# A change to a kernel

A Trainium2 kernel in Tile. Each change is traced through the code before it is run; then its result is given, and at the end why.

## The inputs

The reference program's inputs, by name, type and shape:

~~~text
x: float32 [32, 128, 128]
ctx_1024: float32 [32, 128, 128]
L0_attn_w_in: float32 [384, 128]
L0_attn_b_in: float32 [384]
L0_attn_w_out: float32 [128, 128]
L0_attn_b_out: float32 [128]
L0_xattn_wq: float32 [1024, 128]
L0_xattn_wk: float32 [1024, 128]
L0_xattn_wv: float32 [1024, 128]
L0_xattn_wo: float32 [128, 1024]
L0_ffn_up: float32 [8, 256, 128]
L0_ffn_gate: float32 [8, 256, 128]
L0_ffn_down: float32 [8, 128, 256]
L0_ffn_router: float32 [8, 128]
L0_ffn_w_up_s: float32 [256, 128]
L0_ffn_w_gate_s: float32 [256, 128]
L0_ffn_w_down_s: float32 [128, 256]
~~~

## The kernel

This version passes the check below.

~~~python
from contextlib import ExitStack
import concourse.bass as bass
import concourse.tile as tile
from concourse import mybir
from concourse._compat import with_exitstack
from concourse.masks import make_identity
F32 = mybir.dt.float32
BF16 = mybir.dt.bfloat16
AF = mybir.ActivationFunctionType
ALU = mybir.AluOpType
AX = mybir.AxisListType
PSUM = bass.MemoryType.PSUM
P = 128
B = 32
T = 128
D = 128
NH = 16
NG = 4
HD1 = 8
HD2 = 64
E2 = NH * HD2
WINDOW = 32
NE = 8
FF = 256
CB = 4
NCH = B // CB
CT = CB * T
EPS = 1e-5
NEG = -1e30
@with_exitstack
def decoder_kernel(
    ctx: ExitStack,
    tc: tile.TileContext,
    x: bass.AP,
    ctxT: bass.AP,
    wq1: bass.AP,
    wk1: bass.AP,
    wv1: bass.AP,
    bqk1: bass.AP,
    bv1: bass.AP,
    wo1: bass.AP,
    bo1: bass.AP,
    wq2: bass.AP,
    wk2: bass.AP,
    wv2: bass.AP,
    wo2: bass.AP,
    rope: bass.AP,
    up: bass.AP,
    gate: bass.AP,
    down: bass.AP,
    router: bass.AP,
    up_s: bass.AP,
    gate_s: bass.AP,
    down_s: bass.AP,
    out: bass.AP,
):
    nc = tc.nc
    const = ctx.enter_context(tc.tile_pool(name="const", bufs=1))
    big = ctx.enter_context(tc.tile_pool(name="big", bufs=2))
    work = ctx.enter_context(tc.tile_pool(name="work", bufs=3))
    small = ctx.enter_context(tc.tile_pool(name="small", bufs=4))
    ps_s = ctx.enter_context(tc.tile_pool(name="ps_s", bufs=2, space=PSUM))
    ps_t = ctx.enter_context(tc.tile_pool(name="ps_t", bufs=2, space=PSUM))
    ps_p = ctx.enter_context(tc.tile_pool(name="ps_p", bufs=2, space=PSUM))
    ps_o = ctx.enter_context(tc.tile_pool(name="ps_o", bufs=2, space=PSUM))
    x_all = const.tile([P, B, D], F32, name="x_all")
    ctx_sb = const.tile([P, B, T], F32, name="ctx_sb")
    def load(src, shape, name, eng):
        t = const.tile(shape, F32, name=name)
        eng.dma_start(out=t, in_=src)
        return t
    def load_experts():
        w = {}
        for tag, key, shape, own, shared in (
            ("q", "gate", [P, NE + 1, FF], gate, gate_s),
            ("k", "up", [P, NE + 1, FF], up, up_s),
            ("v", "down", [P, NE + 1, FF // P, D], down, down_s),
        ):
            w[key] = big.tile(shape, F32, tag=tag, name=f"{key}_sb")
            nc.sync.dma_start(out=w[key][:, NE], in_=shared)
            nc.sync.dma_start(out=w[key][:, :NE], in_=own)
        return w
    def load_x(c):
        bs = slice(c * CB, (c + 1) * CB)
        nc.sync.dma_start(out=x_all[:, bs, :], in_=x[bs].rearrange("b t d -> t b d"))
    load_x(0)
    wq1_sb = load(wq1, [P, NG, P], "wq1_sb", nc.scalar)
    wk1_sb = load(wk1, [P, NG, P], "wk1_sb", nc.scalar)
    bqk1_sb = load(bqk1, [P, 2, NG], "bqk1_sb", nc.scalar)
    wv1_sb = load(wv1, [P, D], "wv1_sb", nc.scalar)
    bv1_sb = load(bv1.partition_broadcast(P), [P, D], "bv1_sb", nc.scalar)
    bo1_sb = load(bo1.partition_broadcast(P), [P, D], "bo1_sb", nc.scalar)
    wo1_sb = load(wo1, [P, D], "wo1_sb", nc.scalar)
    for c in range(1, NCH):
        load_x(c)
    rope_sb = load(rope, [P, 4, T], "rope_sb", nc.sync)
    wq2_sb = load(wq2, [P, NG, 2, P], "wq2_sb", nc.sync)
    wk2_sb = load(wk2, [P, NG, 2, P], "wk2_sb", nc.sync)
    wv2_sb = load(wv2, [P, E2], "wv2_sb", nc.sync)
    ctx_flat = ctx_sb.rearrange("d b t -> d (b t)")
    for c in range(NCH):
        cs = slice(c * CT, (c + 1) * CT)
        nc.sync.dma_start(out=ctx_flat[:, cs], in_=ctxT[:, cs])
    wo2_sb = load(wo2, [P, E2 // P, D], "wo2_sb", nc.sync)
    router_sb = load(router, [P, NE], "router_sb", nc.sync)
    ident = const.tile([P, P], F32, name="ident")
    make_identity(nc, ident)
    ident_h = const.tile([P, P], BF16, name="ident_h")
    nc.vector.tensor_copy(ident_h, ident)
    mask = const.tile([P, NG, T], BF16, name="mask")
    nc.gpsimd.memset(mask, 0.0)
    nc.gpsimd.affine_select(
        out=mask, in_=mask, compare_op=ALU.is_ge, fill=NEG,
        base=0, pattern=[[0, NG], [-1, T]], channel_multiplier=1,
    )
    nc.gpsimd.affine_select(
        out=mask, in_=mask, compare_op=ALU.is_ge, fill=NEG,
        base=WINDOW, pattern=[[0, NG], [1, T]], channel_multiplier=-1,
    )
    mhalf = const.tile([P, CB], F32, name="mhalf")
    nc.gpsimd.memset(mhalf, -0.5)
    rank = const.tile([P, NE], F32, name="rank")
    for e in range(NE):
        nc.gpsimd.memset(rank[:, e : e + 1], float(NE - e))
    def bank(pool, name):
        return pool.tile([P, 512], F32, tag="bank", name=name)
    def layernorm(c, name):
        stats = small.tile([P, CB, 6], F32, tag="stats", name=f"stats_{name}")
        mv = small.tile([P, CB, 2], F32, tag="mv", name=f"mv_{name}")
        for i in range(CB):
            nc.vector.bn_stats(out=stats[:, i, :], in_=x_all[:, c * CB + i, :])
            nc.vector.bn_aggr(out=mv[:, i, :], in_=stats[:, i, :])
        ve = small.tile([P, CB], F32, tag="ve", name=f"ve_{name}")
        nc.gpsimd.tensor_scalar(
            ve, mv[:, :, 1:2].rearrange("p b o -> p (b o)"), EPS, None, ALU.add
        )
        rstd = small.tile([P, CB], F32, tag="rstd", name=f"rstd_{name}")
        nc.gpsimd.tensor_tensor(rstd, ve, mhalf, ALU.pow)
        xn = work.tile([P, CB, D], F32, tag="xn", name=f"xn_{name}", bufs=2)
        for i in range(CB):
            nc.vector.tensor_scalar(
                xn[:, i, :], x_all[:, c * CB + i, :], mv[:, i, 0:1], rstd[:, i : i + 1],
                ALU.subtract, ALU.mult,
            )
        pt = bank(ps_p, f"pxn_{name}")
        for i in range(CB):
            nc.tensor.transpose(pt[:, i * T : (i + 1) * T], xn[:, i, :], ident)
        xnT = big.tile([P, CT], F32, tag="xnT", name=f"xnT_{name}")
        nc.scalar.copy(xnT, pt)
        return xn, xnT
    def prep_self(c):
        name = f"s{c}"
        st = {}
        def norm():
            xn, st["xnT"] = layernorm(c, name)
            xs = x_all[:, c * CB : (c + 1) * CB, :]
            nc.gpsimd.tensor_tensor(xs, xs, xn, ALU.add)
            nc.gpsimd.tensor_tensor(
                xs, xs, bo1_sb[:, None, :].to_broadcast([P, CB, D]), ALU.add
            )
            st["q"] = big.tile([P, NG, CT], F32, tag="q", name=f"q1_{name}")
            st["k"] = big.tile([P, NG, CT], F32, tag="k", name=f"k1_{name}")
        def project(which, g):
            w, scale = ((wq1_sb, HD1**-0.5), (wk1_sb, 1.0))[which]
            pp = bank(ps_p, f"pqk_{name}_{which}_{g}")
            nc.tensor.matmul(pp, w[:, g, :], st["xnT"], start=True, stop=True)
            nc.vector.tensor_scalar(
                st["qk"[which]][:, g, :], pp, bqk1_sb[:, which, g : g + 1], scale,
                ALU.add, ALU.mult,
            )
        def values():
            pp = bank(ps_p, f"pv_{name}")
            for i in range(CB):
                nc.tensor.matmul(
                    pp[:, i * D : (i + 1) * D], st["xnT"][:, i * T : (i + 1) * T], wv1_sb,
                    start=True, stop=True,
                )
            st["v"] = big.tile([P, CB, D], F32, tag="v", name=f"v1_{name}")
            nc.vector.tensor_tensor(
                st["v"], pp.rearrange("p (b d) -> p b d", b=CB),
                bv1_sb[:, None, :].to_broadcast([P, CB, D]), ALU.add,
            )
        pieces = [norm]
        for g in range(NG):
            for which in range(2):
                pieces.append(lambda which=which, g=g: project(which, g))
        pieces.append(values)
        return st, pieces
    def prep_cross(c):
        name = f"c{c}"
        st = {}
        cs = slice(c * CT, (c + 1) * CT)
        def norm():
            _, st["xnT"] = layernorm(c, name)
            st["q"] = big.tile([P, NG, 2, CT], F32, tag="q", name=f"q2_{name}")
            st["k"] = big.tile([P, NG, 2, CT], F32, tag="k", name=f"k2_{name}")
            st["v"] = big.tile([P, CB, E2], F32, tag="v", name=f"v2_{name}")
        def rotate(which, g):
            w, src = ((wq2_sb, st["xnT"]), (wk2_sb, ctx_flat[:, cs]))[which]
            pe = bank(ps_p, f"pe_{name}_{which}_{g}")
            nc.tensor.matmul(pe, w[:, g, 0, :], src, start=True, stop=True)
            po = bank(ps_p, f"po_{name}_{which}_{g}")
            nc.tensor.matmul(po, w[:, g, 1, :], src, start=True, stop=True)
            cos = rope_sb[:, 2 * which, None, :].to_broadcast([P, CB, T])
            sin = rope_sb[:, 2 * which + 1, None, :].to_broadcast([P, CB, T])
            dst = st["qk"[which]]
            ev, od = (
                dst[:, g, m, :].rearrange("p (b t) -> p b t", b=CB) for m in range(2)
            )
            pe, po = (p.rearrange("p (b t) -> p b t", b=CB) for p in (pe, po))
            t0, t1 = (
                work.tile(
                    [P, CB, T], F32, tag=f"rope{m}", name=f"rope{m}_{name}_{which}_{g}", bufs=2
                )
                for m in range(2)
            )
            nc.vector.tensor_tensor(ev, pe, cos, ALU.mult)
            nc.vector.tensor_tensor(od, pe, sin, ALU.mult)
            nc.vector.tensor_tensor(t0, po, sin, ALU.mult)
            nc.vector.tensor_tensor(t1, po, cos, ALU.mult)
            nc.gpsimd.tensor_tensor(ev, ev, t0, ALU.subtract)
            nc.gpsimd.tensor_tensor(od, od, t1, ALU.add)
        def values(i):
            for half in range(2):
                hs = slice(half * 512, (half + 1) * 512)
                pp = bank(ps_p, f"pv_{name}_{i}_{half}")
                nc.tensor.matmul(
                    pp, ctx_sb[:, c * CB + i, :], wv2_sb[:, hs], start=True, stop=True
                )
                nc.scalar.copy(st["v"][:, i, hs], pp)
        pieces = [norm]
        for g in range(NG):
            for which in (1, 0):
                pieces.append(lambda which=which, g=g: rotate(which, g))
        for i in range(CB):
            pieces.append(lambda i=i: values(i))
        return st, pieces
    class Unit:
        def __init__(self, kind, c, i, r, st, owner):
            self.kind, self.c, self.i, self.r, self.st = kind, c, i, r, st
            self.b = c * CB + i
            self.own = owner
            self.name = f"{kind}{self.b}_{r}"
        def scores(self):
            rows = slice(32 * self.r, 32 * self.r + 32)
            cols = slice(self.i * T, (self.i + 1) * T)
            q, k = self.st["q"], self.st["k"]
            ps = bank(ps_s, f"s_{self.name}")
            if self.kind == "self":
                for g in range(NG):
                    nc.tensor.matmul(
                        ps[:, g * T : (g + 1) * T], q[rows, g, cols], k[rows, g, cols],
                        start=True, stop=True,
                    )
            else:
                nc.tensor.matmul(
                    ps, ident_h, mask.rearrange("p g t -> p (g t)"), start=True, stop=False
                )
                for g in range(NG):
                    for par in range(2):
                        nc.tensor.matmul(
                            ps[:, g * T : (g + 1) * T],
                            q[rows, g, par, cols], k[rows, g, par, cols],
                            start=False, stop=(g == NG - 1 and par == 1),
                        )
            nm = small.tile([P, NG], F32, tag="nm", name=f"nm_{self.name}")
            nc.vector.tensor_reduce(
                nm, ps.rearrange("p (g t) -> p g t", g=NG), AX.X, ALU.max, negate=True
            )
            self.p = work.tile([P, NG, T], F32, tag="p", name=f"p_{self.name}")
            if self.r == 0:
                self.own["sum"] = small.tile(
                    [P, NG, NG], F32, tag="sum", name=f"sum_{self.name}"
                )
            for g in range(NG):
                nc.scalar.activation(
                    self.p[:, g, :], ps[:, g * T : (g + 1) * T], AF.Exp,
                    bias=nm[:, g : g + 1], accum_out=self.own["sum"][:, self.r, g : g + 1],
                )
        def transposes(self):
            pt = bank(ps_t, f"t_{self.name}")
            for g in range(NG):
                nc.tensor.transpose(pt[:, g * T : (g + 1) * T], self.p[:, g, :], ident)
            self.pT = work.tile([P, NG, T], F32, tag="pT", name=f"pT_{self.name}")
            flat = self.pT.rearrange("p g t -> p (g t)")
            if self.kind == "self" or self.r % 2:
                nc.vector.tensor_copy(flat, pt)
            else:
                nc.scalar.copy(flat, pt)
        def mix(self):
            v, own = self.st["v"], self.own
            if self.kind == "self":
                if self.r == 0:
                    own["o"] = bank(ps_o, f"o_{self.name}")
                for g in range(NG):
                    hs = slice((NG * g + self.r) * HD1, (NG * g + self.r + 1) * HD1)
                    nc.tensor.matmul(
                        own["o"][:, hs], self.pT[:, g, :], v[:, self.i, hs],
                        start=True, stop=True,
                    )
                if self.r == NG - 1:
                    rs = small.tile([P, NG, NG], F32, tag="rs", name=f"rs_{self.name}")
                    nc.vector.reciprocal(rs, own["sum"])
                    own["ctx"] = work.tile([P, D], F32, tag="ctx1", name=f"ctx_{self.name}")
                    nc.vector.tensor_tensor(
                        own["ctx"].rearrange("p (g r d) -> p g r d", g=NG, r=NG),
                        own["o"][:, :D].rearrange("p (g r d) -> p g r d", g=NG, r=NG),
                        rs.rearrange("p r g -> p g r")[:, :, :, None].to_broadcast(
                            [P, NG, NG, HD1]
                        ),
                        ALU.mult,
                    )
            else:
                po = bank(ps_o, f"o_{self.name}")
                for g in range(NG):
                    h = NG * g + self.r
                    nc.tensor.matmul(
                        po[:, g * HD2 : (g + 1) * HD2], self.pT[:, g, :],
                        v[:, self.i, h * HD2 : (h + 1) * HD2], start=True, stop=True,
                    )
                if self.r == 0:
                    own["ctx"] = work.tile([P, E2], F32, tag="h", name=f"ctx_{self.name}")
                rs = small.tile([P, NG], F32, tag="rs", name=f"rs_{self.name}")
                nc.vector.reciprocal(rs, own["sum"][:, self.r, :])
                nc.vector.tensor_tensor(
                    own["ctx"].rearrange("p (g r d) -> p g r d", g=NG, r=NG)[:, :, self.r, :],
                    po[:, : NG * HD2].rearrange("p (g d) -> p g d", g=NG),
                    rs[:, :, None].to_broadcast([P, NG, HD2]), ALU.mult,
                )
        def turn(self):
            own = self.own
            n = 1 if self.kind == "self" else E2 // P
            own["ctxT"] = work.tile(
                [P, n, T], F32, tag=f"ctxT{n}", name=f"ctxT_{self.name}", bufs=2
            )
            for j0 in range(0, n, NG):
                w = min(NG, n - j0)
                pt = bank(ps_t, f"ct_{self.name}_{j0}")
                for j in range(w):
                    nc.tensor.transpose(
                        pt[:, j * T : (j + 1) * T], own["ctx"][:, (j0 + j) * P : (j0 + j + 1) * P],
                        ident,
                    )
                nc.scalar.copy(
                    own["ctxT"][:, j0 : j0 + w, :].rearrange("p j t -> p (j t)"), pt[:, : w * T]
                )
        def project(self):
            own = self.own
            po = bank(ps_o, f"y_{self.name}")
            if self.kind == "self":
                nc.tensor.matmul(po[:, :D], own["ctxT"][:, 0, :], wo1_sb, start=True, stop=True)
            else:
                n = E2 // P
                for j in range(n):
                    nc.tensor.matmul(
                        po[:, :D], own["ctxT"][:, j, :], wo2_sb[:, j, :],
                        start=(j == 0), stop=(j == n - 1),
                    )
            xs = x_all[:, self.b, :]
            nc.vector.tensor_tensor(xs, po[:, :D], xs, ALU.add)
    chunks = [("self", c) for c in range(NCH)] + [("cross", c) for c in range(NCH)]
    prep = {"self": prep_self, "cross": prep_cross}
    ready = [prep[kind](c) for kind, c in chunks[:1]]
    for piece in ready[0][1]:
        piece()
    units = []
    n_units = CB * NG
    def stage(n):
        if n < len(units):
            units[n].scores()
        if 0 <= n - 1 < len(units):
            units[n - 1].transposes()
        if 0 <= n - 2 < len(units):
            units[n - 2].mix()
        if 0 <= n - 3 < len(units) and units[n - 3].r == NG - 1:
            units[n - 3].turn()
        if 0 <= n - 4 < len(units) and units[n - 4].r == NG - 1:
            units[n - 4].project()
    n = 0
    w = None
    for at, (kind, c) in enumerate(chunks):
        st, _ = ready[at]
        pieces = []
        if at + 1 == len(chunks):
            w = load_experts()
        if at + 1 < len(chunks):
            nxt = prep[chunks[at + 1][0]](chunks[at + 1][1])
            ready.append(nxt)
            pieces = list(nxt[1])
        for i in range(CB):
            own = {}
            for r in range(NG):
                units.append(Unit(kind, c, i, r, st, own))
                stage(n)
                n += 1
                if i * NG + r >= n_units - len(pieces) - 1 and pieces:
                    pieces.pop(0)()
        while pieces:
            pieces.pop(0)()
    for _ in range(5):
        stage(n)
        n += 1
    def moe_norm(c):
        name = f"f{c}"
        _, xnT = layernorm(c, name)
        pl = bank(ps_t, f"pl_{name}")
        for i in range(CB):
            nc.tensor.matmul(
                pl[:, i * NE : (i + 1) * NE], xnT[:, i * T : (i + 1) * T], router_sb,
                start=True, stop=True,
            )
        lg = pl[:, : CB * NE].rearrange("p (b e) -> p b e", b=CB)
        top = small.tile([P, CB], F32, tag="top", name=f"top_{name}")
        nc.vector.tensor_reduce(top, lg, AX.X, ALU.max)
        eq = small.tile([P, CB, NE], F32, tag="eq", name=f"eq_{name}")
        nc.vector.tensor_tensor(eq, lg, top[:, :, None].to_broadcast([P, CB, NE]), ALU.is_equal)
        nc.vector.tensor_tensor(
            eq, eq, rank[:, None, :].to_broadcast([P, CB, NE]), ALU.mult
        )
        first = small.tile([P, CB], F32, tag="first", name=f"first_{name}")
        nc.vector.tensor_reduce(first, eq, AX.X, ALU.max)
        oh = small.tile([P, CB, NE], F32, tag="oh", name=f"oh_{name}")
        nc.vector.tensor_tensor(
            oh, eq, first[:, :, None].to_broadcast([P, CB, NE]), ALU.is_equal
        )
        return xnT, oh
    def hidden(c, e, xnT):
        h = work.tile([P, FF // P, CT], F32, tag="h", name=f"h_{c}_{e}")
        for f in range(FF // P):
            fs = slice(f * P, (f + 1) * P)
            pg = bank(ps_s, f"pg_{c}_{e}_{f}")
            nc.tensor.matmul(pg, w["gate"][:, e, fs], xnT, start=True, stop=True)
            pu = bank(ps_p, f"pu_{c}_{e}_{f}")
            nc.tensor.matmul(pu, w["up"][:, e, fs], xnT, start=True, stop=True)
            sg = work.tile([P, CT], F32, tag="p", name=f"sg_{c}_{e}_{f}")
            nc.scalar.activation(sg, pg, AF.Silu)
            nc.vector.tensor_tensor(h[:, f, :], pu, sg, ALU.mult)
        return h
    def combine(c, e, h, oh):
        py = bank(ps_o, f"py_{c}_{e}")
        for i in range(CB):
            for f in range(FF // P):
                nc.tensor.matmul(
                    py[:, i * D : (i + 1) * D], h[:, f, i * T : (i + 1) * T], w["down"][:, e, f, :],
                    start=(f == 0), stop=(f == FF // P - 1),
                )
        xs = x_all[:, c * CB : (c + 1) * CB, :]
        if e == NE:
            nc.vector.tensor_tensor(xs, py.rearrange("p (b d) -> p b d", b=CB), xs, ALU.add)
        else:
            for i in range(CB):
                nc.vector.scalar_tensor_tensor(
                    xs[:, i, :], py[:, i * D : (i + 1) * D], oh[:, i, e : e + 1], xs[:, i, :],
                    ALU.mult, ALU.add,
                )
        if e == NE - 1:
            bs = slice(c * CB, (c + 1) * CB)
            nc.sync.dma_start(out=out[bs].rearrange("b t d -> t b d"), in_=xs)
    order = [NE, *range(NE)]
    state = moe_norm(0)
    waiting = None
    for c in range(NCH):
        xnT, oh = state
        for n, e in enumerate(order):
            h = hidden(c, e, xnT)
            if waiting is not None:
                combine(*waiting)
            waiting = (c, e, h, oh)
            if n == len(order) - 3 and c + 1 < NCH:
                state = moe_norm(c + 1)
    combine(*waiting)
def _arranged(v):
    import numpy as np
    v = {k: np.asarray(a) for k, a in v.items()}
    f = np.float32
    def heads(w):
        padded = np.zeros((D, NG, NG, 32), f)
        padded[..., :HD1] = w.T.reshape(D, NG, NG, HD1)
        return padded.reshape(D, NG, P)
    def pairs(w):
        return w.reshape(NG, NG, HD2 // 2, 2, D).transpose(4, 0, 3, 1, 2).reshape(D, NG, 2, P)
    w_in, b_in = v["L0_attn_w_in"], v["L0_attn_b_in"]
    bqk = np.zeros((NG, 32, 2, NG), f)
    bqk[:, :HD1] = b_in[: 2 * D].reshape(2, NG, NG, HD1).transpose(2, 3, 0, 1)
    freqs = (1.0 / f(10000.0) ** (np.arange(0, HD2, 2, dtype=f) / f(HD2))).astype(f)
    ang = (np.arange(T, dtype=f)[:, None] * freqs[None, :]).astype(f)
    cos, sin = (np.tile(t(ang).astype(f).T, (NG, 1)) for t in (np.cos, np.sin))
    scale = f(HD2**-0.5)
    down, down_s = v["L0_ffn_down"], v["L0_ffn_w_down_s"]
    arrays = {
        "x": v["x"],
        "ctxT": v["ctx_1024"].reshape(B * T, D).T,
        "wq1": heads(w_in[:D]),
        "wk1": heads(w_in[D : 2 * D]),
        "wv1": w_in[2 * D :].T,
        "bqk1": bqk.reshape(P, 2, NG),
        "bv1": b_in[2 * D :],
        "wo1": v["L0_attn_w_out"].T,
        "bo1": v["L0_attn_b_out"],
        "wq2": pairs(v["L0_xattn_wq"]),
        "wk2": pairs(v["L0_xattn_wk"]),
        "wv2": v["L0_xattn_wv"].T,
        "wo2": v["L0_xattn_wo"].T.reshape(E2 // P, P, D).transpose(1, 0, 2),
        "rope": np.stack([cos * scale, sin * scale, cos, sin], axis=1),
        "up": v["L0_ffn_up"].transpose(2, 0, 1),
        "gate": v["L0_ffn_gate"].transpose(2, 0, 1),
        "down": down.transpose(2, 0, 1).reshape(FF // P, P, NE, D).transpose(1, 2, 0, 3),
        "router": v["L0_ffn_router"].T,
        "up_s": v["L0_ffn_w_up_s"].T,
        "gate_s": v["L0_ffn_w_gate_s"].T,
        "down_s": down_s.T.reshape(FF // P, P, D).transpose(1, 0, 2),
    }
    return {k: np.ascontiguousarray(a) for k, a in arrays.items()}
def kernel(**inputs):
    import concourse.bacc as bacc
    from concourse.bass_utils import run_bass_kernel_spmd
    nc = bacc.Bacc("TRN2", target_bir_lowering=False, num_devices=1)
    arrays, args = {}, []
    for name, a in _arranged(inputs).items():
        arrays[f"in_{name}_dram"] = a
        args.append(
            nc.dram_tensor(
                f"in_{name}_dram", a.shape, mybir.dt.from_np(a.dtype), kind="ExternalInput"
            ).ap()
        )
    args.append(nc.dram_tensor("out_0_dram", (B, T, D), F32, kind="ExternalOutput").ap())
    with tile.TileContext(nc) as tc:
        decoder_kernel(tc, *args)
    r = run_bass_kernel_spmd(nc, [arrays], core_ids=[0])
    return r.results[0]["out_0_dram"]
~~~

## The check

Each version is built for the chip and then run in the instruction-level simulator with its race detector on. The run must end, and the outputs must be finite and agree with the reference within bounds. A version can fail by a data race, a semaphore race, a deadlock, NaN or inf, wrong values, a read of memory that it has not written, or a refusal by the build. The simulator fills memory that was never written with NaN and refuses most reads of bytes that still belong to an earlier tile. Tile gives a tile its slot at its first write; tiles of one tag take their slots in the order in which the code first writes them, while other ready work may be reordered; a deadlock over slots is found when the kernel is built. The race detector takes semaphore waits and drains, with what follows from them, as order. Queue order serves between TensorE's matmuls and transposes, except in the row-tile case below; on another engine it does not order a compute instruction's write after an earlier compute instruction's read, whatever the distance. It also counts as data races, when nothing orders them, two engines on one PSUM bank and 32-partition quadrant, reads included; two matmuls from different row tiles of one tiling mode into one bank and quadrant; and two Pool instructions in which different Q7 cores both read or both write the same 16 partitions, the cores being counted from each operand's start partition. A wait on an engine's compute instruction covers its earlier compute instructions. Most reads of SBUF or PSUM bytes last written under another tensor's name are refused, padding included.

## Change 1, to the kernel above

~~~diff
--- before.py
+++ after.py
@@ -6,6 +6,7 @@
 from concourse.masks import make_identity
 F32 = mybir.dt.float32
 BF16 = mybir.dt.bfloat16
+I32 = mybir.dt.int32
 AF = mybir.ActivationFunctionType
 ALU = mybir.AluOpType
 AX = mybir.AxisListType
@@ -46,12 +47,9 @@
     wo2: bass.AP,
     rope: bass.AP,
     up: bass.AP,
-    gate: bass.AP,
     down: bass.AP,
+    shared_e: bass.AP,
     router: bass.AP,
-    up_s: bass.AP,
-    gate_s: bass.AP,
-    down_s: bass.AP,
     out: bass.AP,
 ):
     nc = tc.nc
@@ -70,16 +68,15 @@
         eng.dma_start(out=t, in_=src)
         return t
     def load_experts():
-        w = {}
-        for tag, key, shape, own, shared in (
-            ("q", "gate", [P, NE + 1, FF], gate, gate_s),
-            ("k", "up", [P, NE + 1, FF], up, up_s),
-            ("v", "down", [P, NE + 1, FF // P, D], down, down_s),
-        ):
-            w[key] = big.tile(shape, F32, tag=tag, name=f"{key}_sb")
-            nc.sync.dma_start(out=w[key][:, NE], in_=shared)
-            nc.sync.dma_start(out=w[key][:, :NE], in_=own)
-        return w
+        w_up = big.tile([P, NE, 2, FF], F32, tag="q", name="up_sb")
+        nc.sync.dma_start(out=w_up, in_=up)
+        w_down = big.tile([P, NE, FF // P, D], F32, tag="v", name="down_sb")
+        nc.sync.dma_start(out=w_down, in_=down)
+        s_all = big.tile([P, 2 * FF + FF // P * D], F32, tag="k", name="shared_sb")
+        nc.sync.dma_start(out=s_all, in_=shared_e)
+        s_up = s_all[:, : 2 * FF].rearrange("p (w f) -> p w f", w=2)
+        s_down = s_all[:, 2 * FF :].rearrange("p (f d) -> p f d", f=FF // P)
+        return w_up, w_down, s_up, s_down
     def load_x(c):
         bs = slice(c * CB, (c + 1) * CB)
         nc.sync.dma_start(out=x_all[:, bs, :], in_=x[bs].rearrange("b t d -> t b d"))
@@ -319,7 +316,7 @@
                         v[:, self.i, h * HD2 : (h + 1) * HD2], start=True, stop=True,
                     )
                 if self.r == 0:
-                    own["ctx"] = work.tile([P, E2], F32, tag="h", name=f"ctx_{self.name}")
+                    own["ctx"] = work.tile([P, E2], F32, tag="h", name=f"ctx_{self.name}", bufs=2)
                 rs = small.tile([P, NG], F32, tag="rs", name=f"rs_{self.name}")
                 nc.vector.reciprocal(rs, own["sum"][:, self.r, :])
                 nc.vector.tensor_tensor(
@@ -377,12 +374,11 @@
         if 0 <= n - 4 < len(units) and units[n - 4].r == NG - 1:
             units[n - 4].project()
     n = 0
-    w = None
     for at, (kind, c) in enumerate(chunks):
         st, _ = ready[at]
         pieces = []
         if at + 1 == len(chunks):
-            w = load_experts()
+            w_up, w_down, s_up, s_down = load_experts()
         if at + 1 < len(chunks):
             nxt = prep[chunks[at + 1][0]](chunks[at + 1][1])
             ready.append(nxt)
@@ -400,9 +396,28 @@
     for _ in range(5):
         stage(n)
         n += 1
-    def moe_norm(c):
+    NBLK = B * T // P + NE - 1
+    ROWS = NE * B * T + NBLK * P
+    dram = ctx.enter_context(tc.tile_pool(name="dram", bufs=1, space=bass.MemoryType.DRAM))
+    rows_in = dram.tile([ROWS, D], F32, name="rows_in")
+    rows_out = dram.tile([ROWS, D], F32, name="rows_out")
+    place = const.tile([P, B], I32, name="place")
+    seen = const.tile([P, NE], F32, name="seen")
+    nc.gpsimd.memset(seen, 0.0)
+    earlier = const.tile([P, P], F32, name="earlier")
+    nc.gpsimd.memset(earlier, 1.0)
+    nc.gpsimd.affine_select(
+        out=earlier, in_=earlier, compare_op=ALU.is_gt, fill=0.0,
+        base=0, pattern=[[1, P]], channel_multiplier=-1,
+    )
+    first_row = const.tile([P, NE], F32, name="first_row")
+    for e in range(NE):
+        nc.gpsimd.memset(first_row[:, e : e + 1], float(e * B * T))
+    all_ones = const.tile([P, P], F32, name="all_ones")
+    nc.gpsimd.memset(all_ones, 1.0)
+    def route(c):
         name = f"f{c}"
-        _, xnT = layernorm(c, name)
+        xn, xnT = layernorm(c, name)
         pl = bank(ps_t, f"pl_{name}")
         for i in range(CB):
             nc.tensor.matmul(
@@ -423,52 +438,139 @@
         nc.vector.tensor_tensor(
             oh, eq, first[:, :, None].to_broadcast([P, CB, NE]), ALU.is_equal
         )
-        return xnT, oh
-    def hidden(c, e, xnT):
-        h = work.tile([P, FF // P, CT], F32, tag="h", name=f"h_{c}_{e}")
+        before = small.tile([P, CB, NE], F32, tag="before", name=f"before_{name}")
+        nc.gpsimd.tensor_copy(before[:, 0, :], seen)
+        for i in range(1, CB):
+            nc.gpsimd.tensor_tensor(before[:, i, :], before[:, i - 1, :], oh[:, i - 1, :], ALU.add)
+        nc.gpsimd.tensor_tensor(seen, before[:, CB - 1, :], oh[:, CB - 1, :], ALU.add)
+        pr = bank(ps_t, f"pr_{name}")
+        nc.tensor.matmul(
+            pr[:, : CB * NE], earlier, oh.rearrange("p b e -> p (b e)"), start=True, stop=False
+        )
+        nc.tensor.matmul(
+            pr[:, : CB * NE], all_ones, before.rearrange("p b e -> p (b e)"), start=False, stop=True
+        )
+        row = small.tile([P, CB, NE], F32, tag="row", name=f"row_{name}")
+        nc.vector.tensor_tensor(
+            row, pr[:, : CB * NE].rearrange("p (b e) -> p b e", b=CB),
+            first_row[:, None, :].to_broadcast([P, CB, NE]), ALU.add,
+        )
+        nc.vector.tensor_tensor(row, row, oh, ALU.mult)
+        at = small.tile([P, CB], F32, tag="at", name=f"at_{name}")
+        nc.vector.tensor_reduce(at, row, AX.X, ALU.add)
+        nc.vector.tensor_copy(place[:, c * CB : (c + 1) * CB], at)
+        for i in range(CB):
+            b = c * CB + i
+            nc.gpsimd.indirect_dma_start(
+                out=rows_in, out_offset=bass.IndirectOffsetOnAxis(place[:, b : b + 1], 0),
+                in_=xn[:, i, :], in_offset=None,
+            )
+        return xnT
+    def shared(c, xnT):
+        h = work.tile([P, FF // P, CT], F32, tag="h", name=f"h_{c}", bufs=2)
         for f in range(FF // P):
             fs = slice(f * P, (f + 1) * P)
-            pg = bank(ps_s, f"pg_{c}_{e}_{f}")
-            nc.tensor.matmul(pg, w["gate"][:, e, fs], xnT, start=True, stop=True)
-            pu = bank(ps_p, f"pu_{c}_{e}_{f}")
-            nc.tensor.matmul(pu, w["up"][:, e, fs], xnT, start=True, stop=True)
-            sg = work.tile([P, CT], F32, tag="p", name=f"sg_{c}_{e}_{f}")
+            pg = bank(ps_s, f"pg_{c}_{f}")
+            nc.tensor.matmul(pg, s_up[:, 0, fs], xnT, start=True, stop=True)
+            pu = bank(ps_p, f"pu_{c}_{f}")
+            nc.tensor.matmul(pu, s_up[:, 1, fs], xnT, start=True, stop=True)
+            sg = work.tile([P, CT], F32, tag="p", name=f"sg_{c}_{f}")
             nc.scalar.activation(sg, pg, AF.Silu)
             nc.vector.tensor_tensor(h[:, f, :], pu, sg, ALU.mult)
-        return h
-    def combine(c, e, h, oh):
-        py = bank(ps_o, f"py_{c}_{e}")
+        py = bank(ps_o, f"py_{c}")
         for i in range(CB):
             for f in range(FF // P):
                 nc.tensor.matmul(
-                    py[:, i * D : (i + 1) * D], h[:, f, i * T : (i + 1) * T], w["down"][:, e, f, :],
+                    py[:, i * D : (i + 1) * D], h[:, f, i * T : (i + 1) * T], s_down[:, f, :],
                     start=(f == 0), stop=(f == FF // P - 1),
                 )
         xs = x_all[:, c * CB : (c + 1) * CB, :]
-        if e == NE:
-            nc.vector.tensor_tensor(xs, py.rearrange("p (b d) -> p b d", b=CB), xs, ALU.add)
-        else:
-            for i in range(CB):
-                nc.vector.scalar_tensor_tensor(
-                    xs[:, i, :], py[:, i * D : (i + 1) * D], oh[:, i, e : e + 1], xs[:, i, :],
-                    ALU.mult, ALU.add,
-                )
-        if e == NE - 1:
-            bs = slice(c * CB, (c + 1) * CB)
-            nc.sync.dma_start(out=out[bs].rearrange("b t d -> t b d"), in_=xs)
-    order = [NE, *range(NE)]
-    state = moe_norm(0)
-    waiting = None
+        nc.vector.tensor_tensor(xs, py.rearrange("p (b d) -> p b d", b=CB), xs, ALU.add)
     for c in range(NCH):
-        xnT, oh = state
-        for n, e in enumerate(order):
-            h = hidden(c, e, xnT)
-            if waiting is not None:
-                combine(*waiting)
-            waiting = (c, e, h, oh)
-            if n == len(order) - 3 and c + 1 < NCH:
-                state = moe_norm(c + 1)
-    combine(*waiting)
+        shared(c, route(c))
+    blocks = const.tile([1, 2, NBLK], I32, name="blocks")
+    pc = bank(ps_t, "pc")
+    nc.tensor.matmul(pc[:, :NE], all_ones, seen, start=True, stop=True)
+    step = small.tile([1, B], F32, name="step", bufs=1)
+    nc.gpsimd.iota(step, pattern=[[P, B]], base=0, channel_multiplier=0,
+                   allow_small_or_imprecise_dtypes=True)
+    over = work.tile([1, NE, B], F32, tag="ctxT8", name="over", bufs=2)
+    nc.vector.tensor_tensor(
+        over, pc[:1, :NE, None].to_broadcast([1, NE, B]),
+        step[:, None, :].to_broadcast([1, NE, B]), ALU.is_gt,
+    )
+    need = small.tile([1, NE], F32, name="need", bufs=1)
+    nc.vector.tensor_reduce(need, over, AX.X, ALU.add)
+    last = small.tile([1, NE], F32, name="last", bufs=1)
+    nc.vector.tensor_copy(last, need)
+    for e in range(1, NE):
+        nc.vector.tensor_tensor(
+            last[:, e : e + 1], last[:, e - 1 : e], need[:, e : e + 1], ALU.add
+        )
+    number = small.tile([1, NBLK], F32, name="number", bufs=1)
+    nc.gpsimd.iota(number, pattern=[[1, NBLK]], base=0, channel_multiplier=0,
+                   allow_small_or_imprecise_dtypes=True)
+    past = work.tile([1, NBLK, NE], F32, tag="ctxT8", name="past", bufs=2)
+    nc.vector.tensor_tensor(
+        past, number[:, :, None].to_broadcast([1, NBLK, NE]),
+        last[:, None, :].to_broadcast([1, NBLK, NE]), ALU.is_ge,
+    )
+    expert = small.tile([1, NBLK], F32, name="expert", bufs=1)
+    nc.vector.tensor_reduce(expert, past, AX.X, ALU.add)
+    nc.vector.tensor_tensor(past, past, need[:, None, :].to_broadcast([1, NBLK, NE]), ALU.mult)
+    start = small.tile([1, NBLK], F32, name="start", bufs=1)
+    nc.vector.tensor_reduce(start, past, AX.X, ALU.add)
+    nc.vector.tensor_tensor(start, number, start, ALU.subtract)
+    nc.vector.tensor_scalar(start, start, float(P), None, ALU.mult)
+    used = small.tile([1, NBLK], F32, name="used", bufs=1)
+    nc.vector.tensor_scalar(used, expert, float(NE - 1), None, ALU.min)
+    nc.vector.tensor_copy(blocks[:, 0, :], used)
+    nc.vector.tensor_scalar(expert, expert, float(B * T), None, ALU.mult)
+    nc.vector.tensor_tensor(start, start, expert, ALU.add)
+    nc.vector.tensor_copy(blocks[:, 1, :], start)
+    for n in range(NBLK):
+        row = nc.sync.value_load(blocks[:, 1, n : n + 1], min_val=0, max_val=ROWS - P)
+        e = nc.tensor.value_load(blocks[:, 0, n : n + 1], min_val=0, max_val=NE - 1)
+        xb = work.tile([P, D], F32, tag="rope0", name=f"xb_{n}", bufs=2)
+        nc.sync.dma_start(out=xb, in_=rows_in[bass.ds(row, P), :])
+        pt = bank(ps_t, f"xbt_{n}")
+        nc.tensor.transpose(pt[:, :P], xb, ident)
+        xbT = work.tile([P, P], F32, tag="rope1", name=f"xbT_{n}", bufs=2)
+        nc.vector.tensor_copy(xbT, pt[:, :P])
+        pu = bank(ps_s, f"pu_{n}")
+        nc.tensor.matmul(
+            pu, xbT, w_up[:, bass.ds(e, 1)].rearrange("p o u f -> p (o u f)"), start=True, stop=True
+        )
+        sg = work.tile([P, FF], F32, tag="p", name=f"sg_{n}")
+        nc.scalar.activation(sg, pu[:, :FF], AF.Silu)
+        h = work.tile([P, FF], F32, tag="pT", name=f"hb_{n}")
+        nc.vector.tensor_tensor(h, pu[:, FF:], sg, ALU.mult)
+        ph = bank(ps_p, f"ph_{n}")
+        for f in range(FF // P):
+            nc.tensor.transpose(ph[:, f * P : (f + 1) * P], h[:, f * P : (f + 1) * P], ident)
+        hT = work.tile([P, FF // P, P], F32, tag="xn", name=f"hT_{n}", bufs=2)
+        nc.vector.tensor_copy(hT.rearrange("p f t -> p (f t)"), ph[:, :FF])
+        py = bank(ps_o, f"pyb_{n}")
+        for f in range(FF // P):
+            nc.tensor.matmul(
+                py[:, :D], hT[:, f, :],
+                w_down[:, bass.ds(e, 1), f, :].rearrange("p o d -> p (o d)"),
+                start=(f == 0), stop=(f == FF // P - 1),
+            )
+        y = work.tile([P, D], F32, tag="ctxT1", name=f"y_{n}", bufs=2)
+        nc.scalar.copy(y, py[:, :D])
+        nc.sync.dma_start(out=rows_out[bass.ds(row, P), :], in_=y)
+    for c in range(NCH):
+        for i in range(CB):
+            b = c * CB + i
+            y = work.tile([P, D], F32, tag="ctxT8", name=f"yb_{b}", bufs=2)
+            nc.gpsimd.indirect_dma_start(
+                out=y, out_offset=None,
+                in_=rows_out, in_offset=bass.IndirectOffsetOnAxis(place[:, b : b + 1], 0),
+            )
+            nc.vector.tensor_tensor(x_all[:, b, :], y, x_all[:, b, :], ALU.add)
+        bs = slice(c * CB, (c + 1) * CB)
+        nc.sync.dma_start(out=out[bs].rearrange("b t d -> t b d"), in_=x_all[:, bs, :])
 def _arranged(v):
     import numpy as np
     v = {k: np.asarray(a) for k, a in v.items()}
@@ -486,7 +588,6 @@
     ang = (np.arange(T, dtype=f)[:, None] * freqs[None, :]).astype(f)
     cos, sin = (np.tile(t(ang).astype(f).T, (NG, 1)) for t in (np.cos, np.sin))
     scale = f(HD2**-0.5)
-    down, down_s = v["L0_ffn_down"], v["L0_ffn_w_down_s"]
     arrays = {
         "x": v["x"],
         "ctxT": v["ctx_1024"].reshape(B * T, D).T,
@@ -502,13 +603,17 @@
         "wv2": v["L0_xattn_wv"].T,
         "wo2": v["L0_xattn_wo"].T.reshape(E2 // P, P, D).transpose(1, 0, 2),
         "rope": np.stack([cos * scale, sin * scale, cos, sin], axis=1),
-        "up": v["L0_ffn_up"].transpose(2, 0, 1),
-        "gate": v["L0_ffn_gate"].transpose(2, 0, 1),
-        "down": down.transpose(2, 0, 1).reshape(FF // P, P, NE, D).transpose(1, 2, 0, 3),
+        "up": np.stack([v["L0_ffn_gate"], v["L0_ffn_up"]], axis=1).transpose(3, 0, 1, 2),
+        "down": v["L0_ffn_down"].reshape(NE, D, FF // P, P).transpose(3, 0, 2, 1),
+        "shared": np.concatenate(
+            [
+                v["L0_ffn_w_gate_s"].T,
+                v["L0_ffn_w_up_s"].T,
+                v["L0_ffn_w_down_s"].reshape(D, FF // P, P).transpose(2, 1, 0).reshape(P, -1),
+            ],
+            axis=1,
+        ),
         "router": v["L0_ffn_router"].T,
-        "up_s": v["L0_ffn_w_up_s"].T,
-        "gate_s": v["L0_ffn_w_gate_s"].T,
-        "down_s": down_s.T.reshape(FF // P, P, D).transpose(1, 0, 2),
     }
     return {k: np.ascontiguousarray(a) for k, a in arrays.items()}
 def kernel(**inputs):
~~~

### Trace

1. The hunks, in order.
- `I32` is added, and the signature takes `up, down, shared_e, router`.
- `load_experts` loads `up_sb` [P,8,2,256] on tag "q", `down_sb` [P,8,2,128] on "v" and `shared_sb` [P,768] on "k", all in `big`.
- The cross `ctx` tile, tag "h", goes to `bufs=2`, and `w` becomes four names.
- New DRAM tiles `rows_in` and `rows_out` [ROWS,128]; new constants `place`, `seen`, `earlier`, `first_row`, `all_ones`.
- `moe_norm` becomes `route`: `before`, bank `pr` in `ps_t`, `row`, `at`, and an indirect scatter of `xn` into `rows_in`.
- `hidden` and `combine` become `shared`.
- A block table is built: `pc`, `step`, `over`, `need`, `last`, `past`, `expert`, `start`, `used`, `blocks`.
- A loop over NBLK blocks loads from `rows_in` at a register offset and stores to `rows_out`.
- A gather from `rows_out` is added to `x_all` and stored to `out`.
- `_arranged` changes its layouts.

2. Arguments and layouts. `arrays` now ends `rope, up, down, shared, router`, and the arguments go by position, so "shared" lands on `shared_e`. `np.stack([gate, up], axis=1)` is [NE,2,FF,D], transposed to [D,NE,2,FF], with gate at index 0. `pu[:, :FF]` therefore holds gate, which Silu takes. `down` becomes [P,NE,2,D] with FF index f*128+p, the order of `hT`. `shared` is 256+256+256 = 768 columns, equal to `2 * FF + FF // P * D`.

3. SBUF space. `up_sb` is 8*2*256*4 = 16384 bytes, and tag "q" already holds `q2` at 4*2*512*4 = 16384. `down_sb` is 8192 against `v2` at 16384; `shared_sb` is 3072. Tag "h" gives back 4096 bytes. `earlier` and `all_ones` add 1024, `place` 128, `blocks` 312, `before` and `row` 512 each, and the one-row tiles under 1 KiB together. `over` (1024) and `past` (39*8*4 = 1248) fit the 4096 slots of "ctxT8". The net change is a few hundred bytes less; there is no growth, so no total is formed. No PSUM pool is added.

4. Does tag "h" at two slots block? The `ctx` of batch b is first written in `mix` of its r=0 unit, at stage 4b+2, and last read in `turn` at stage 4b+3+3 = 4b+6. Batch b+1 writes at 4b+6 into the other slot. Batch b+2 writes at 4b+10, after the first slot is free. Two slots suffice.

5. The expert loads. They are written during the last chunk. Each of "q", "k", "v" has one slot held by chunk 7 and one by chunk 6, whose remaining reads (`mix` of its last units) need no expert tile. The loads wait for that release and close no cycle.

6. Row numbering. `earlier` keeps 1 where column − partition > 0, so as `lhsT` it gives output token m the count of tokens k < m of the same batch with that expert. `before[:, 0]` copies `seen`, which `memset` wrote; `all_ones` sums it over partitions into the count from earlier batches. `pr` takes `start=True`, then `start=False` on the same 32 columns, one group in its own bank. Adding e*4096 and masking with `oh` gives a unique row below 32768, exact in fp32. The Pool operands all start at partition 0, so each Q7 core stays on its own 16 partitions. `row` has one PSUM input only.

7. What does the scatter write? Each of the 32 `indirect_dma_start` calls moves 128 rows of `xn`, 4096 rows in all. The indices are unique inside a DMA, as the Trainium skill page "DMA: Bandwidth & Descriptors" requires. With count_e tokens on expert e, the rows written are e*4096 up to e*4096+count_e−1. ROWS = 8*4096 + 39*128 = 32768 + 4992 = 37760. No other line has `rows_in` as destination: there is no memset and no zero fill. So 33664 rows are never written.

8. The residual. `shared(c, route(c))` adds into `xs` after `layernorm` has read it, on the same `x_all` tile that Tile tracks. `xn` has two slots and is released once the scatters complete. This closes.

9. The block table, with sample counts 500, 520, 490, 530, 512, 510, 524, 510 (sum 4096). `over` is count > 128j, so `need` = ceil(count/128) = 4,5,4,5,4,4,5,4 and `last` = 4,9,13,18,22,26,31,35. For n=0, `expert` = 0 and `start` = 0. For n=3, `expert` = 0 and `start` = 384. For n=4, `expert` = 1, offset 0, `start` = 4096. For n=35 all eight `past` are 1: `expert` = 8, `used` = 7, `start` = 32768. For n=38, `start` = 32768 + 384 = 33152, below `ROWS - P` = 37632. The bounds hold.

10. Who has written what `nc.sync.dma_start(out=xb, in_=rows_in[bass.ds(row, P), :])` reads?
- n=0 reads rows 0–127, all scattered.
- n=3 reads rows 384–511, of which only 384–499 were scattered; rows 500–511 were never written.
- n=35 to 38 read rows from 32768 up, a region no index reaches.

Is this so for any data? The sum of `need` is at least 32. If every count is a multiple of 128 the sum is 32 and blocks 32–38 read only rows of the spare region. Otherwise some expert ends in a part-filled block. In either case an unwritten row is read: the loop loads 39*128 = 4992 rows and only 4096 were written.

11. Where do those rows go? Unwritten memory holds NaN in the simulator, so they enter `xb` as NaN. The transpose makes them columns of `xbT`, the matmul makes them output partitions of `pu`, and Silu, `h`, `hT`, `py` and `y` carry them into `rows_out`. A matmul row depends on its own token only, and the gather uses `place`, which names valid rows. If the transposes move values without mixing them, the final output stays finite. The NaN is present on the way regardless, and the read of unwritten `rows_in` comes before it.

12. Remaining places. `value_load` and the register-indexed `w_up[:, bass.ds(e, 1)]` are new; the moving operand is 512 columns, one bank. How the builder orders a register load against the write of `blocks` is not among the printed lines. `last[:, e]` reads what the previous VectorE instruction wrote, a read-after-write that Tile covers with its semaphores. Could two stores to `rows_out` overlap? Block offsets within an expert are distinct and stay under 4096, and spare blocks are distinct above 32768, so none do. The gather reads only rows that a block stored. Two `iota` calls write fp32 on one partition with the flag that allows it.

13. Weighing. The one fault certain on every schedule and for any routing is the load of `xb` from rows of `rows_in` that nothing wrote. It is met at the first part-filled or spare block, before any output is stored. It can surface as a read of unwritten memory at the DMA itself or as NaN in the instructions that follow; the read is first in the dataflow. A build refusal of the register-held operands is possible, though no printed line shows one. The forecast is a failure on the unwritten read, with NaN on the way as second choice.

Verdict before the run: it reads memory that it has not written, or goes out of bounds (chance of passing: 15 in 100).

### Result

The version produced NaN or inf.

~~~text
NonfiniteError: rows_in_10093 has 15744 nan elements, 96.09375%
~~~

## Trying a fix

Step 10 found this fault. The message's 15744 elements are 123 rows of 128, 96.09375% of the 16384 in one [128, 128] load from `rows_in`, so only 5 rows were scattered: a part-filled block. A repair must define every row before the scatters.

~~~diff
--- before.py
+++ after.py
@@ -402,4 +402,13 @@
     rows_in = dram.tile([ROWS, D], F32, name="rows_in")
     rows_out = dram.tile([ROWS, D], F32, name="rows_out")
+    blank = work.tile([P, D], F32, tag="rope0", name="blank", bufs=2)
+    nc.gpsimd.memset(blank, 0.0)
+    n_fill = ROWS // P // 5
+    for k in range(5):
+        fill = rows_in[k * n_fill * P : (k + 1) * n_fill * P, :]
+        nc.sync.dma_start(
+            out=fill.rearrange("(n p) d -> p n d", p=P),
+            in_=blank[:, None, :].to_broadcast([P, n_fill, D]),
+        )
     place = const.tile([P, B], I32, name="place")
     seen = const.tile([P, NE], F32, name="seen")
~~~

Five stores of 59*128 rows cover all 37760, and Tile should order each scatter after them, so padding rows carry zeros through the experts. `blank` reuses a 2048-byte slot of "rope0", so SBUF does not grow. Each store names 7552 runs of 512 bytes, below the printed limit per engine. The remaining risks are the order of scatters against the fill and the final gather from `rows_out`, whose unused rows stay unwritten. Chance of passing: 77 in 100.

The patched version passed the check.

The run confirms that five stores over 37760 rows close the read, and that `rows_out` needs no fill under this check; the patched version was not run on a chip. The patch cures the fault, but each scatter now waits for the fill. "Every row" is wider than needed: only the 4992 loaded rows count, though routing decides which. "Before the scatters" holds for a fill that covers scattered rows; a fill of padding rows alone need only come before the loads. The limit per engine that the try calls printed is the one on the Trainium skill page "DMA: Bandwidth & Descriptors", 65,535 descriptors for a DMA issued from SP, and 7552 runs stay below it.

## Why change 1 failed

The rule is the check's: memory never written is filled with NaN, so every row that a fixed-size load can touch needs a writer ordered before it. Before the change there was no DRAM scratch: the expert matmuls took `xnT` whole from `layernorm`, so there was no padding row to read.

On a chip the padding would hold whatever bytes the memory held. They would reach real tokens only if the transposes mix rows, which no run tested.

The trace in hindsight. The forecast named the right fault but ranked its form second: step 13 and the verdict put a read of unwritten memory first, and the run ended in NaN. Step 10 decided the fault, on step 7's count. The stop came as a NaN report on `rows_in` itself, before that block's later tiles of step 11.

The result settles step 13's doubt: the build accepted the register-held operands, which the patched version keeps. The reported block was part-filled, not spare; step 9 used sample counts, not the run's. Step 12 left open how the builder orders `value_load` after `blocks`; the patched version passed with those lines unchanged. Step 11's condition on the transposes was not tested alone, since the padding is now 0.

To carry over. When a change scatters rows into a DRAM scratch tile and reads it back in fixed-size blocks, count rows written against rows loaded, part-filled and spare blocks included. Where rows are loaded that no scatter writes, look for a fill ordered before the load, and before the scatter too if it covers scattered rows.
